# A change to a kernel

A Trainium2 kernel in raw Bass. Each change is traced through the code before it is run; then its result is given, and at the end why.

## The inputs

From the reference program:

~~~python
kernel_name = 'mk_recurrent_d1_jaxref_r4_5c8bf4'
~~~

The reference program's inputs, by name, type and shape:

~~~text
L0_attn_x: float32 [8, 512, 256]
L0_attn_W1q: float32 [256, 256]
L0_attn_b1q: float32 [256]
L0_attn_W2q: float32 [256, 256]
L0_attn_b2q: float32 [256]
L0_attn_W1k: float32 [256, 256]
L0_attn_b1k: float32 [256]
L0_attn_W2k: float32 [256, 256]
L0_attn_b2k: float32 [256]
L0_attn_W1v: float32 [256, 256]
L0_attn_b1v: float32 [256]
L0_attn_W2v: float32 [256, 256]
L0_attn_b2v: float32 [256]
L0_attn_ln_w: float32 [256]
L0_attn_ln_b: float32 [256]
L0_ffn_W1: float32 [1024, 256]
L0_ffn_b1: float32 [1024]
L0_ffn_W2: float32 [256, 1024]
L0_ffn_b2: float32 [256]
~~~

## The kernel

This version passes the check below. Parts that the changes do not touch are left out, as marked.

~~~python
import concourse.bass as bass
from concourse import mybir
from contextlib import ExitStack
FP32 = mybir.dt.float32
FP32R = mybir.dt.float32r
ALU = mybir.AluOpType
ACT = mybir.ActivationFunctionType
P = 128
B, T, C = 8, 512, 256
F = 4 * C
TT = T // P
CK = C // P
FT = F // P
EPS = 1e-5
INV_SCALE = 1.0 / float((C * T) ** 0.5)
LO_HI, HI_LO, HI_HI = ("lo", "hi"), ("hi", "lo"), ("hi", "hi")
FULL = (LO_HI, HI_LO, HI_HI)
AT_L1, AT_F1, AT_K, AT_D, AT_V, AT_Y0, AT_S, AT_Y1, AT_XT, AT_O = 0, 6, 14, 16, 17, 19, 20, 24, 26, 28
FILLS, BANKS = 32, 8
S_COLS = [T - j * P for j in range(TT)]
S_AT = [sum(S_COLS[:j]) for j in range(TT)]
COL_B1, COL_B2, COL_F1 = 0, 6, 10
ROW_B2V, ROW_F2, ROW_LNW, ROW_LNB = range(4)
WARM_UP = 14
RING = 7
def gated_block(nc, x, w_qkv, w1t, w2t, cols, rows, out):
    ctx = ExitStack()
    with ctx:
        def sb(name, shape, dt=FP32):
            return ctx.enter_context(nc.sbuf_tensor(name, shape, dt))
        def sem(name):
            return ctx.enter_context(nc.semaphore(name))
        ident = sb("ident", [P, P])
        ones = sb("ones", [P, P])
# ... lines 35 to 37 left out
        row = sb("row", [P, 4, C])
        w = {"hi": sb("w_hi", [P, 5, CK, C], FP32R), "lo": sb("w_lo", [P, 5, CK, C], FP32R)}
        z_bias = sb("z_bias", [P, CK])
        d_weight = sb("d_weight", [P, CK, 2], FP32R)
        d_const = sb("d_const", [P, 1])
        w1q = sb("w1q", [P, CK, F], FP32R)
        w2q = sb("w2q", [P, FT, C], FP32R)
        abs_sum = sb("abs_sum", [P, 2])
        thr = sb("thr", [P, 2])
        neg_thr = sb("neg_thr", [P, 2])
        x_all = sb("x_all", [P, B, TT, C])
        xn = sb("xn", [P, TT, C])
        y = sb("y", [P, TT, C])
        gw = sb("gw", [P, TT, C])
        v32 = sb("v32", [P, TT, C])
        v = {"hi": sb("v_hi", [P, TT, C], FP32R), "lo": sb("v_lo", [P, TT, C], FP32R)}
# ... lines 54 to 60 left out
        o_mean = sb("o_mean", [P, TT])
        o_var = sb("o_var", [P, TT])
        o_rstd = sb("o_rstd", [P, TT])
        xT = {"hi": sb("xT_hi", [P, CK, T], FP32R), "lo": sb("xT_lo", [P, CK, T], FP32R)}
        act32 = sb("act32", [P, RING, T])
        g = {"hi": sb("g_hi", [P, 6, T], FP32R), "lo": sb("g_lo", [P, 6, T], FP32R)}
        r = {"hi": sb("r_hi", [P, FT, T], FP32R), "lo": sb("r_lo", [P, FT, T], FP32R)}
        z = {"hi": sb("z_hi", [P, CK, T], FP32R), "lo": sb("z_lo", [P, CK, T], FP32R)}
        d_sum = sb("d_sum", [P, TT])
        d = sb("d", [P, TT])
        s32 = sb("s32", [P, sum(S_COLS)])
        s = {"hi": sb("s_hi", [P, sum(S_COLS)], FP32R), "lo": sb("s_lo", [P, sum(S_COLS)], FP32R)}
        bank = [ctx.enter_context(nc.psum_tensor(f"bank{n}", [P, T], FP32)) for n in range(BANKS)]
        raw1 = x_all[:, 3:5].rearrange("p a t c -> p (a t c)")
        raw2 = x_all[:, 1:3].rearrange("p a t c -> p (a t c)")
        raw_qkv = x_all[:, 5:8].rearrange("p a t c -> p (a t c)").rearrange("p (n k c) -> p n k c", n=6, k=CK)
        flags = s32[:, 0:F]
        abs_out = r["lo"][:, 0:4].rearrange("p a t -> p (a t)")
        x0_loaded = [sem(f"x0_loaded{h}") for h in range(2)]
        x_loaded, cols_loaded, rows_loaded = sem("x_loaded"), sem("cols_loaded"), sem("rows_loaded")
# ... lines 81 to 84 left out
        folded, fold_hi_made, fold_read = sem("folded"), sem("fold_hi_made"), sem("fold_read")
        abs_summed, gamma_summed, thr_made = sem("abs_summed"), sem("gamma_summed"), sem("thr_made")
        flags_made, w1_quantized, w2_quantized = sem("flags_made"), sem("w1_quantized"), sem("w2_quantized")
        x_stats_made, x_var_made, x_rstd_made, xn_made = (
            sem("x_stats_made"), sem("x_var_made"), sem("x_rstd_made"), sem("xn_made"))
        xT_summed, l1_summed, f1_summed, z_summed, d_summed, v_summed, y_summed, s_summed, o_summed = (
            sem(n) for n in ("xT_summed", "l1_summed", "f1_summed", "z_summed", "d_summed", "v_summed", "y_summed",
                             "s_summed", "o_summed"))
        l1_read, f1_read, d_read, v_read, y_read, s_read, o_read = (
            sem(n) for n in ("l1_read", "f1_read", "d_read", "v_read", "y_read", "s_read", "o_read"))
        xT_hi_made, xT_split = sem("xT_hi_made"), sem("xT_split")
        g_split, r_split = sem("g_split"), sem("r_split")
        z_hi_made, z_split, d_made = sem("z_hi_made"), sem("z_split"), sem("d_made")
        v_hi_made, v_split = sem("v_hi_made"), sem("v_split")
        s_hi_made, s_split = sem("s_hi_made"), sem("s_split")
        silu_made, gw_made, gb_part, gb_made = sem("silu_made"), sem("gw_made"), sem("gb_part"), sem("gb_made")
        o_stats_made, o_var_made, o_rstd_made = sem("o_stats_made"), sem("o_var_made"), sem("o_rstd_made")
        out_made, stored = sem("out_made"), sem("stored")
        STAGES = ((AT_L1, 6, l1_read, 6, 0), (AT_F1, FT, f1_read, FT, 0), (AT_K, 2, z_split, 2, 0),
                  (AT_D, 1, d_read, 1, 0), (AT_V, 2, v_read, 2, 0), (AT_Y0, 1, y_read, 3, 0),
                  (AT_S, TT, s_read, TT, 0), (AT_Y1, 2, y_read, 3, 1), (AT_XT, CK, xT_split, CK, CK),
                  (AT_O, TT, o_read, TT, 0))
        def reading_of(at):
# ... lines 108 to 112 left out
        def _(sp):
            def load_x(b):
                sp.dma_start(x_all[:, b], x[b].rearrange("(t p) c -> p t c", p=P)).then_inc(x_loaded, 16)
            def load_square(n):
                sp.dma_start(raw_qkv[:, n], w_qkv[n].rearrange("(k p) c -> p k c", p=P)).then_inc(qkv_loaded[n], 16)
            sp.dma_start(x_all[:, 0, 0:2], x[0, 0:2 * P].rearrange("(t p) c -> p t c", p=P)).then_inc(x0_loaded[0], 16)
            load_square(0)
            load_square(1)
            sp.dma_start(raw1.rearrange("p (k f) -> p k f", k=CK),
                         w1t.rearrange("(k p) f -> p k f", p=P)).then_inc(raw1_loaded, 16)
            load_square(2)
            sp.dma_start(raw2.rearrange("p (f c) -> p f c", f=FT),
                         w2t.rearrange("(f p) c -> p f c", p=P)).then_inc(raw2_loaded, 16)
            for n in range(3, 6):
                load_square(n)
            sp.wait_ge(w1_quantized, 2)
            sp.wait_ge(w2_quantized, 2)
            load_x(1)
            sp.wait_ge(w_split, 3)
            sp.wait_ge(w2v_split, 1)
            sp.wait_ge(folded, 2)
            with sp.Fori(2, B) as b:
                sp.wait_ge(x_loaded, 16 * b - 16)
                load_x(b)
            with sp.Fori(0, B) as b:
                for h in range(2):
                    sp.wait_ge(out_made, 2 * b + h + 1)
                    sp.dma_start(out[b, h * 2 * P:(h + 1) * 2 * P].rearrange("(t p) c -> p t c", p=P),
                                 x_all[:, b, 2 * h:2 * h + 2]).then_inc(stored, 16)
            sp.wait_ge(stored, 2 * 16 * B)
        @block.gpsimd
        def _(pool):
            nc.gpsimd.memset(ident[:], 0.0).then_inc(ident_zero, 1)
# ... lines 146 to 160 left out
            nc.gpsimd.tensor_tensor(w["lo"][:, 4], raw_qkv[:, 5], w["hi"][:, 4].bitcast(FP32),
                                    ALU.subtract).then_inc(w2v_split, 1)
            def batch(i, last=False):
                for m in range(6):
                    pool.wait_ge(l1_read, 6 * i + m + 1)
                    nc.gpsimd.tensor_tensor(g["lo"][:, m], act32[:, m], g["hi"][:, m].bitcast(FP32),
                                            ALU.subtract).then_inc(g_split, 1)
                if not last:
                    x_rstd_of(i + 1)
                pool.wait_ge(v_hi_made, i + 1)
                nc.gpsimd.tensor_tensor(v["lo"][:], v32[:], v["hi"][:].bitcast(FP32),
                                        ALU.subtract).then_inc(v_split, 1)
                def offset(h):
                    half = slice(2 * h, 2 * h + 2)
                    pool.wait_ge(gw_made, 2 * i + h + 1)
                    nc.gpsimd.tensor_tensor(y[:, half], y[:, half], row[:, ROW_LNB:ROW_LNB + 1].broadcast_to((P, 2, C)),
                                            ALU.mult).then_inc(gb_part, 1)
                    pool.wait_ge(gb_part, 2 * i + h + 1)
                    nc.gpsimd.tensor_tensor(x_all[:, i, half], x_all[:, i, half], y[:, half],
                                            ALU.add).then_inc(gb_made, 1)
                def o_rstd_of(h):
                    half = slice(2 * h, 2 * h + 2)
                    pool.wait_ge(o_var_made, 2 * i + h + 1)
                    nc.gpsimd.tensor_tensor(o_rstd[:, half], o_var[:, half], neg_half[:, half],
                                            ALU.pow).then_inc(o_rstd_made, 1)
                offset(0)
                o_rstd_of(0)
                offset(1)
                o_rstd_of(1)
            pool.wait_ge(rows_loaded, 16)
            batch(0)
            with pool.Fori(1, B - 1) as i:
                batch(i)
            batch(B - 1, last=True)
        @block.scalar
        def _(act):
            act.dma_start(x_all[:, 0, 2:4], x[0, 2 * P:T].rearrange("(t p) c -> p t c", p=P)).then_inc(x0_loaded[1], 16)
            act.dma_start(col[:], cols).then_inc(cols_loaded, 16)
            act.dma_start(row[:], rows.rearrange("(o r) c -> o r c", o=1).broadcast_to((P, 4, C))).then_inc(rows_loaded, 16)
            def weight_hi(n, raw):
                act.wait_ge(qkv_loaded[raw], 16)
                nc.scalar.copy(w["hi"][:, n], raw_qkv[:, raw]).then_inc(w_hi_made, 1)
# ... lines 203 to 207 left out
            def xT_hi(b):
                for k in range(CK):
                    act.wait_ge(xT_summed, 2 * b + k + 1)
                    nc.scalar.copy(xT["hi"][:, k], bank[(AT_XT + k) % BANKS][:]).then_inc(xT_hi_made, 1)
            weight_hi(0, 0)
            weight_hi(1, 1)
            xT_hi(0)
            abs_sum_of(0, raw1, raw1_loaded)
            weight_hi(2, 2)
            abs_sum_of(1, raw2, raw2_loaded)
            act.wait_ge(cols_loaded, 16)
            def batch(i, first=False, last=False):
                for m in range(6):
# ... lines 221 to 223 left out
                    b1 = col[:, COL_B1 + m:COL_B1 + m + 1]
                    nc.scalar.activation(g["hi"][:, m], bank[(AT_L1 + m) % BANKS][:], ACT.Gelu, bias=b1)
                    nc.scalar.activation(act32[:, m], bank[(AT_L1 + m) % BANKS][:], ACT.Gelu, bias=b1).then_inc(l1_read, 1)
                    if first and m == 3:
                        weight_hi(4, 5)
                        act.wait_ge(folded, 1)
                        nc.scalar.copy(w["hi"][:, 3].rearrange("p k c -> p (k c)"), bank[6][:]).then_inc(fold_hi_made, 1)
                for f in range(FT):
                    slot = (6 + f) % RING
                    act.wait_ge(f1_summed, 8 * i + f + 1)
# ... lines 234 to 249 left out
                                         bias=z_bias[:, k:k + 1]).then_inc(z_hi_made, 1)
                act.wait_ge(v_read, 2 * i + 2)
                nc.scalar.copy(v["hi"][:], v32[:]).then_inc(v_hi_made, 1)
                def silu(h, ready):
                    act.wait_ge(y_read, ready)
                    nc.scalar.activation(y[:, 2 * h:2 * h + 2], y[:, 2 * h:2 * h + 2], ACT.Silu).then_inc(silu_made, 1)
                silu(0, 3 * i + 1)
                for j in range(TT):
                    act.wait_ge(s_read, 4 * i + j + 1)
                    at = slice(S_AT[j], S_AT[j] + S_COLS[j])
                    nc.scalar.copy(s["hi"][:, at], s32[:, at]).then_inc(s_hi_made, 1)
                if not last:
                    xT_hi(i + 1)
                silu(1, 3 * i + 3)
            batch(0, first=True)
            with act.Fori(1, B - 1) as i:
                batch(i)
            batch(B - 1, last=True)
        @block.vector
        def _(dve):
            STEPS = TT + 5
            HALF_STEPS = 2 + 5
# ... lines 272 to 296 left out
            def xT_lo(b):
                for k in range(CK):
                    dve.wait_ge(xT_hi_made, 2 * b + k + 1)
                    nc.vector.tensor_tensor(xT["lo"][:, k], bank[(AT_XT + k) % BANKS][:],
                                            xT["hi"][:, k].bitcast(FP32), ALU.subtract).then_inc(xT_split, 1)
            x_statistics(0, first=True)
            x_normalise(0)
            def split_weight(n):
                dve.wait_ge(w_hi_made, n + 1)
                nc.vector.tensor_tensor(w["lo"][:, n], raw_qkv[:, n], w["hi"][:, n].bitcast(FP32),
                                        ALU.subtract).then_inc(w_split, 1)
            split_weight(0)
            split_weight(1)
            xT_lo(0)
            for n, raw, quant, done in ((0, raw1, w1q[:].rearrange("p a b -> p (a b)"), w1_quantized),
                                        (1, raw2, w2q[:].rearrange("p a b -> p (a b)"), w2_quantized)):
                dve.wait_ge(gamma_summed, n + 1)
                total = bank[4 + n][:, 0:1]
                nc.vector.tensor_scalar(thr[:, n:n + 1], total, 0.5 / (C * F), 0.5 * EPS,
                                        ALU.mult, ALU.add).then_inc(thr_made, 1)
                nc.vector.tensor_scalar(neg_thr[:, n:n + 1], total, -0.5 / (C * F), -0.5 * EPS,
# ... lines 318 to 325 left out
                    dve.wait_ge(flags_made, 2 * n + h + 1)
                    nc.vector.scalar_tensor_tensor(quant[:, part], raw[:, part], thr[:, n:n + 1], flags,
                                                   ALU.is_gt, ALU.subtract).then_inc(done, 1)
                if n == 0:
                    split_weight(2)
            dve.wait_ge(fold_hi_made, 1)
            nc.vector.tensor_tensor(w["lo"][:, 3].rearrange("p k c -> p (k c)"), bank[6][:],
                                    w["hi"][:, 3].rearrange("p k c -> p (k c)").bitcast(FP32),
                                    ALU.subtract).then_inc(fold_read, 1)
            dve.wait_ge(folded, 2)
            nc.vector.tensor_copy(z_bias[:], bank[7][:, 0:CK])
            nc.vector.tensor_copy(d_const[:], bank[7][:, 2 * CK:2 * CK + 1])
            nc.vector.tensor_copy(d_weight[:, :, 0], bank[7][:, CK:2 * CK]).then_inc(fold_hi_made, 1)
            dve.wait_ge(fold_hi_made, 2)
            nc.vector.tensor_tensor(d_weight[:, :, 1], bank[7][:, CK:2 * CK], d_weight[:, :, 0].bitcast(FP32),
                                    ALU.subtract).then_inc(fold_read, 1)
            dve.wait_ge(rows_loaded, 16)
            dve.wait_ge(cols_loaded, 16)
            dve.wait_ge(consts_made, 4)
            def batch(i, last=False):
# ... lines 346 to 349 left out
                    nc.vector.tensor_tensor(r["lo"][:, f], act32[:, (6 + f) % RING], r["hi"][:, f].bitcast(FP32),
                                            ALU.subtract).then_inc(r_split, 1)
# ... lines 352 to 355 left out
                    nc.vector.scalar_tensor_tensor(z["lo"][:, k], bank[(AT_K + k) % BANKS][:], z_bias[:, k:k + 1],
                                                   z["hi"][:, k].bitcast(FP32), ALU.add, ALU.subtract).then_inc(z_split, 1)
                dve.wait_ge(d_summed, i + 1)
                nc.vector.tensor_reduce(d_sum[:], bank[AT_D % BANKS][:, 0:2 * TT].rearrange("p (t e) -> p t e", e=2),
                                        mybir.AxisListType.X, ALU.add).then_inc(d_read, 1)
                dve.wait_ge(d_read, i + 1)
                nc.vector.tensor_scalar(d[:], d_sum[:], d_const[:, 0:1], None, ALU.add).then_inc(d_made, 1)
                for n in range(2):
                    dve.wait_ge(v_summed, 2 * i + n + 1)
                    nc.vector.tensor_tensor(v32[:, 2 * n:2 * n + 2],
# ... lines 366 to 368 left out
                def y_bias(at, t, tiles, ready):
                    dve.wait_ge(y_summed, ready)
                    nc.vector.tensor_tensor(y[:, t:t + tiles],
                                            bank[at % BANKS][:, 0:tiles * C].rearrange("p (t c) -> p t c", t=tiles),
                                            row[:, ROW_F2:ROW_F2 + 1].broadcast_to((P, tiles, C)),
                                            ALU.add).then_inc(y_read, 1)
                def gate(h):
                    half = slice(2 * h, 2 * h + 2)
                    dve.wait_ge(silu_made, 2 * i + h + 1)
                    nc.vector.tensor_tensor(gw[:, half], y[:, half], row[:, ROW_LNW:ROW_LNW + 1].broadcast_to((P, 2, C)),
                                            ALU.mult).then_inc(gw_made, 1)
                y_bias(AT_Y0, 0, 2, 3 * i + 1)
                dve.wait_ge(d_made, i + 1)
                def s_scale(j):
                    dve.wait_ge(s_summed, 4 * i + j + 1)
                    src = bank[(AT_S + j) % BANKS]
                    last_op = nc.vector.scalar_tensor_tensor(s32[:, S_AT[j]:S_AT[j] + P], src[:, 0:P], d[:, j:j + 1],
                                                             causal[:], ALU.add, ALU.mult)
                    if S_COLS[j] > P:
                        last_op = nc.vector.tensor_scalar(s32[:, S_AT[j] + P:S_AT[j] + S_COLS[j]], src[:, P:S_COLS[j]],
                                                          d[:, j:j + 1], INV_SCALE, ALU.add, ALU.mult)
                    last_op.then_inc(s_read, 1)
                def s_lo(j):
                    dve.wait_ge(s_hi_made, 4 * i + j + 1)
                    at = slice(S_AT[j], S_AT[j] + S_COLS[j])
                    nc.vector.tensor_tensor(s["lo"][:, at], s32[:, at], s["hi"][:, at].bitcast(FP32),
                                            ALU.subtract).then_inc(s_split, 1)
                s_scale(0)
                for j in range(1, TT):
                    s_scale(j)
                    s_lo(j - 1)
                s_lo(TT - 1)
                gate(0)
                y_bias(AT_Y1, 2, 1, 3 * i + 2)
                y_bias(AT_Y1 + 1, 3, 1, 3 * i + 3)
                if not last:
                    xT_lo(i + 1)
                gate(1)
                for h in range(2):
                    for t in (2 * h, 2 * h + 1):
                        dve.wait_ge(o_summed, 4 * i + t + 1)
                        nc.vector.bn_stats(o_stats[:, t], bank[(AT_O + t) % BANKS][:, 0:C]).then_inc(o_stats_made, 1)
                    aggregate(o_stats, o_part, o_mean, o_var, o_stats_made, HALF_STEPS * (2 * i + h) + 2, o_var_made,
                              slice(2 * h, 2 * h + 2))
                    for t in (2 * h, 2 * h + 1):
                        nc.vector.scalar_tensor_tensor(gw[:, t], bank[(AT_O + t) % BANKS][:, 0:C], o_mean[:, t:t + 1],
                                                       gw[:, t], ALU.subtract, ALU.mult).then_inc(o_read, 1)
                for h in range(2):
                    dve.wait_ge(o_rstd_made, 2 * i + h + 1)
                    dve.wait_ge(gb_made, 2 * i + h + 1)
                    dve.wait_ge(o_read, 4 * i + 2 * h + 2)
                    for t in (2 * h, 2 * h + 1):
                        last_op = nc.vector.scalar_tensor_tensor(x_all[:, i, t], gw[:, t], o_rstd[:, t:t + 1],
                                                                 x_all[:, i, t], ALU.mult, ALU.add)
                    last_op.then_inc(out_made, 1)
            batch(0)
            with dve.Fori(1, B - 1) as i:
                batch(i)
            batch(B - 1, last=True)
        @block.tensor
        def _(pe):
            def claim(i, at, first=False):
                read, per_batch, count = reading_of((at - BANKS) % FILLS)
                if at >= BANKS:
                    pe.wait_ge(read, per_batch * i + count)
                elif not first:
                    pe.wait_ge(read, per_batch * (i - 1) + count)
                elif read is xT_split:
                    pe.wait_ge(read, count - CK)
                return bank[at % BANKS]
            def transpose_x(i, b, first=False):
                for k in range(CK):
                    dst = bank[(AT_XT + k) % BANKS] if first else claim(i, AT_XT + k)
                    pe.wait_ge(xn_made, 4 * b + 4)
                    for t in range(TT):
                        last = nc.tensor.transpose(dst[:, t * P:(t + 1) * P], xn[:, t, k * P:(k + 1) * P], ident[:])
                    last.then_inc(xT_summed, 1)
            pe.wait_ge(consts_made, 4)
            for _ in range(WARM_UP):
                nc.tensor.matmul(bank[7][:, 0:P], ones[:], ident[:], start=True, stop=True)
            transpose_x(0, 0, first=True)
            def split_product(dst, pairs):
                for n, (a, b) in enumerate(pairs):
                    last = nc.tensor.matmul(dst, a, b, start=(n == 0), stop=(n == len(pairs) - 1))
                return last
            def fold_weights():
                for n in (3, 4):
                    pe.wait_ge(qkv_loaded[n], 16)
                pe.wait_ge(cols_loaded, 16)
                w2qT, w2kT = raw_qkv[:, 3], raw_qkv[:, 4]
                b2q, b2k = col[:, COL_B2:COL_B2 + CK], col[:, COL_B2 + CK:COL_B2 + 2 * CK]
                for n in range(CK):
                    last = split_product(bank[6][:, n * C:(n + 1) * C],
                                         [(w2kT[:, k, n * P:(n + 1) * P], w2qT[:, k]) for k in range(CK)])
                last.then_inc(folded, 1)
                for n in range(CK):
                    split_product(bank[7][:, n:n + 1],
                                  [(w2qT[:, k, n * P:(n + 1) * P], b2k[:, k:k + 1]) for k in range(CK)])
                    split_product(bank[7][:, CK + n:CK + n + 1],
                                  [(w2kT[:, k, n * P:(n + 1) * P], b2q[:, k:k + 1]) for k in range(CK)])
                split_product(bank[7][:, 2 * CK:2 * CK + 1],
                              [(b2q[:, k:k + 1].broadcast_to((P, P)), b2k[:, k:k + 1])
                               for k in range(CK)]).then_inc(folded, 1)
            def ffn_out(i, at, tiles):
                dst = claim(i, at)
                for n, t in enumerate(tiles):
                    last = split_product(dst[:, n * C:(n + 1) * C],
                                         [(r[part][:, f, t * P:(t + 1) * P], w2q[:, f])
                                          for part in ("lo", "hi") for f in range(FT)])
                last.then_inc(y_summed, 1)
            def batch(i, first=False, last=False):
                pe.wait_ge(xT_split, 2 * i + 2)
                for m in range(6):
                    if first:
                        pe.wait_ge(w_split, m // 2 + 1)
                    dst = claim(i, AT_L1 + m, first)
                    h = slice((m % 2) * P, (m % 2 + 1) * P)
                    split_product(dst[:], [(w[a][:, m // 2, k, h], xT[b][:, k])
                                           for a, b in FULL for k in range(CK)]).then_inc(l1_summed, 1)
                    if first and m in (1, 2):
                        pe.wait_ge(abs_summed, m)
                        nc.tensor.matmul(bank[3 + m][:, 0:1], ones[:], abs_sum[:, m - 1:m],
                                         start=True, stop=True).then_inc(gamma_summed, 1)
                    if first and m == 3:
                        fold_weights()
                        pe.wait_ge(thr_made, 4)
                if first:
                    pe.wait_ge(w1_quantized, 2)
                    pe.wait_ge(fold_read, 2)
                for f in range(FT):
                    dst = claim(i, AT_F1 + f, first)
                    split_product(dst[:], [(w1q[:, k, f * P:(f + 1) * P], xT[part][:, k])
                                           for part in ("lo", "hi") for k in range(CK)]).then_inc(f1_summed, 1)
                pe.wait_ge(g_split, 6 * i + 4)
                for n in range(CK):
                    dst = claim(i, AT_K + n)
                    h = slice(n * P, (n + 1) * P)
                    split_product(dst[:], [(w[a][:, 3, k, h], g[b][:, 2 + k])
                                           for a, b in FULL for k in range(CK)]).then_inc(z_summed, 1)
                dst = claim(i, AT_D)
                for t in range(TT):
                    done = split_product(dst[:, 2 * t:2 * t + 2],
                                         [(g[a][:, 2 + k, t * P:(t + 1) * P], d_weight[:, k])
                                          for a in ("lo", "hi") for k in range(CK)])
                done.then_inc(d_summed, 1)
                pe.wait_ge(g_split, 6 * i + 6)
                if first:
                    pe.wait_ge(w2v_split, 1)
# ... lines 517 to 530 left out
                    split_product(dst[:, 0:S_COLS[j]], [(z[a][:, k, j * P:(j + 1) * P], g[b][:, k, j * P:T])
                                                        for a, b in FULL for k in range(CK)]).then_inc(s_summed, 1)
                ffn_out(i, AT_Y1, (2,))
                ffn_out(i, AT_Y1 + 1, (3,))
                if not last:
                    transpose_x(i, i + 1)
                pe.wait_ge(v_split, i + 1)
                for t in range(TT):
                    pe.wait_ge(s_split, 4 * i + t + 1)
                    dst = claim(i, AT_O + t)
                    split_product(dst[:, 0:C], [(s[a][:, S_AT[j] + (t - j) * P:S_AT[j] + (t - j + 1) * P], v[b][:, j])
                                                for a, b in FULL for j in range(t + 1)]).then_inc(o_summed, 1)
            batch(0, first=True)
            with pe.Fori(1, B - 1) as i:
                batch(i)
            batch(B - 1, last=True)
def kernel(**inputs):
# ... lines 548 to 565 left out
    aps = {n: nc.dram_tensor(f"in_{n}", a.shape, FP32, kind="ExternalInput").ap() for n, a in arrays.items()}
    out = nc.dram_tensor("out", (B, T, C), FP32, kind="ExternalOutput").ap()
# ... lines 568 to 572 left out
~~~

## The check

Each version is built for the chip and then run in the instruction-level simulator with its race detector on. The run must end, and the outputs must be finite and agree with the reference within bounds. A version can fail by a data race, a semaphore race, a deadlock, NaN or inf, wrong values, a read of memory that it has not written, or a refusal by the build. The simulator fills memory that was never written with NaN and refuses most reads of bytes that still belong to an earlier tile.

## Change 1, to the kernel above

~~~diff
--- before.py
+++ after.py
@@ -13,8 +13,7 @@
 FT = F // P
 EPS = 1e-5
 INV_SCALE = 1.0 / float((C * T) ** 0.5)
-LO_HI, HI_LO, HI_HI = ("lo", "hi"), ("hi", "lo"), ("hi", "hi")
-FULL = (LO_HI, HI_LO, HI_HI)
+FULL = (("hi", "hi"), ("lo", "hi"), ("hi", "lo"))
 AT_L1, AT_F1, AT_K, AT_D, AT_V, AT_Y0, AT_S, AT_Y1, AT_XT, AT_O = 0, 6, 14, 16, 17, 19, 20, 24, 26, 28
 FILLS, BANKS = 32, 8
 S_COLS = [T - j * P for j in range(TT)]
@@ -38,7 +37,7 @@
         row = sb("row", [P, 4, C])
         w = {"hi": sb("w_hi", [P, 5, CK, C], FP32R), "lo": sb("w_lo", [P, 5, CK, C], FP32R)}
         z_bias = sb("z_bias", [P, CK])
-        d_weight = sb("d_weight", [P, CK, 2], FP32R)
+        d_weight = {"hi": sb("d_weight_hi", [P, CK, P], FP32R), "lo": sb("d_weight_lo", [P, CK, P], FP32R)}
         d_const = sb("d_const", [P, 1])
         w1q = sb("w1q", [P, CK, F], FP32R)
         w2q = sb("w2q", [P, FT, C], FP32R)
@@ -66,11 +65,14 @@
         g = {"hi": sb("g_hi", [P, 6, T], FP32R), "lo": sb("g_lo", [P, 6, T], FP32R)}
         r = {"hi": sb("r_hi", [P, FT, T], FP32R), "lo": sb("r_lo", [P, FT, T], FP32R)}
         z = {"hi": sb("z_hi", [P, CK, T], FP32R), "lo": sb("z_lo", [P, CK, T], FP32R)}
-        d_sum = sb("d_sum", [P, TT])
+        d_masked = sb("d_masked", [P, P])
         d = sb("d", [P, TT])
         s32 = sb("s32", [P, sum(S_COLS)])
         s = {"hi": sb("s_hi", [P, sum(S_COLS)], FP32R), "lo": sb("s_lo", [P, sum(S_COLS)], FP32R)}
         bank = [ctx.enter_context(nc.psum_tensor(f"bank{n}", [P, T], FP32)) for n in range(BANKS)]
+        GAMMA = (bank[4][:, 0:1], bank[7][:, T - 1:T])
+        FOLD_Z, FOLD_D = bank[7][:, 2 * P:2 * P + CK], bank[7][:, 2 * P + CK:2 * P + CK + 1]
+        FOLD_DW = bank[7][:, 0:2 * P].rearrange("p (k m) -> p k m", k=CK)
         raw1 = x_all[:, 3:5].rearrange("p a t c -> p (a t c)")
         raw2 = x_all[:, 1:3].rearrange("p a t c -> p (a t c)")
         raw_qkv = x_all[:, 5:8].rearrange("p a t c -> p (a t c)").rearrange("p (n k c) -> p n k c", n=6, k=CK)
@@ -94,14 +96,15 @@
             sem(n) for n in ("l1_read", "f1_read", "d_read", "v_read", "y_read", "s_read", "o_read"))
         xT_hi_made, xT_split = sem("xT_hi_made"), sem("xT_split")
         g_split, r_split = sem("g_split"), sem("r_split")
-        z_hi_made, z_split, d_made = sem("z_hi_made"), sem("z_split"), sem("d_made")
+        z_hi_made, z_split = sem("z_hi_made"), sem("z_split")
         v_hi_made, v_split = sem("v_hi_made"), sem("v_split")
         s_hi_made, s_split = sem("s_hi_made"), sem("s_split")
         silu_made, gw_made, gb_part, gb_made = sem("silu_made"), sem("gw_made"), sem("gb_part"), sem("gb_made")
         o_stats_made, o_var_made, o_rstd_made = sem("o_stats_made"), sem("o_var_made"), sem("o_rstd_made")
         out_made, stored = sem("out_made"), sem("stored")
+        o_normalised, o_weighted, gated = sem("o_normalised"), sem("o_weighted"), sem("gated")
         STAGES = ((AT_L1, 6, l1_read, 6, 0), (AT_F1, FT, f1_read, FT, 0), (AT_K, 2, z_split, 2, 0),
-                  (AT_D, 1, d_read, 1, 0), (AT_V, 2, v_read, 2, 0), (AT_Y0, 1, y_read, 3, 0),
+                  (AT_D, 1, d_read, TT, TT - 1), (AT_V, 2, v_read, 2, 0), (AT_Y0, 1, y_read, 3, 0),
                   (AT_S, TT, s_read, TT, 0), (AT_Y1, 2, y_read, 3, 1), (AT_XT, CK, xT_split, CK, CK),
                   (AT_O, TT, o_read, TT, 0))
         def reading_of(at):
@@ -120,11 +123,11 @@
             load_square(1)
             sp.dma_start(raw1.rearrange("p (k f) -> p k f", k=CK),
                          w1t.rearrange("(k p) f -> p k f", p=P)).then_inc(raw1_loaded, 16)
-            load_square(2)
+            for n in range(2, 5):
+                load_square(n)
             sp.dma_start(raw2.rearrange("p (f c) -> p f c", f=FT),
                          w2t.rearrange("(f p) c -> p f c", p=P)).then_inc(raw2_loaded, 16)
-            for n in range(3, 6):
-                load_square(n)
+            load_square(5)
             sp.wait_ge(w1_quantized, 2)
             sp.wait_ge(w2_quantized, 2)
             load_x(1)
@@ -134,12 +137,17 @@
             with sp.Fori(2, B) as b:
                 sp.wait_ge(x_loaded, 16 * b - 16)
                 load_x(b)
-            with sp.Fori(0, B) as b:
-                for h in range(2):
-                    sp.wait_ge(out_made, 2 * b + h + 1)
-                    sp.dma_start(out[b, h * 2 * P:(h + 1) * 2 * P].rearrange("(t p) c -> p t c", p=P),
-                                 x_all[:, b, 2 * h:2 * h + 2]).then_inc(stored, 16)
-            sp.wait_ge(stored, 2 * 16 * B)
+            def store(b, t, tiles, ready):
+                sp.wait_ge(out_made, ready)
+                sp.dma_start(out[b, t * P:(t + tiles) * P].rearrange("(t p) c -> p t c", p=P),
+                             x_all[:, b, t:t + tiles]).then_inc(stored, 16)
+            with sp.Fori(0, B - 1) as b:
+                store(b, 0, 2, 2 * b + 1)
+                store(b, 2, 2, 2 * b + 2)
+            store(B - 1, 0, 2, 2 * B - 1)
+            store(B - 1, 2, 1, 2 * B)
+            store(B - 1, 3, 1, 2 * B + 1)
+            sp.wait_ge(stored, 16 * (2 * B + 1))
         @block.gpsimd
         def _(pool):
             nc.gpsimd.memset(ident[:], 0.0).then_inc(ident_zero, 1)
@@ -170,23 +178,28 @@
                 pool.wait_ge(v_hi_made, i + 1)
                 nc.gpsimd.tensor_tensor(v["lo"][:], v32[:], v["hi"][:].bitcast(FP32),
                                         ALU.subtract).then_inc(v_split, 1)
-                def offset(h):
-                    half = slice(2 * h, 2 * h + 2)
-                    pool.wait_ge(gw_made, 2 * i + h + 1)
-                    nc.gpsimd.tensor_tensor(y[:, half], y[:, half], row[:, ROW_LNB:ROW_LNB + 1].broadcast_to((P, 2, C)),
+                def offset(t, tiles, n):
+                    part = slice(t, t + tiles)
+                    pool.wait_ge(gw_made, 2 * i + n)
+                    nc.gpsimd.tensor_tensor(y[:, part], y[:, part], row[:, ROW_LNB:ROW_LNB + 1].broadcast_to((P, tiles, C)),
                                             ALU.mult).then_inc(gb_part, 1)
-                    pool.wait_ge(gb_part, 2 * i + h + 1)
-                    nc.gpsimd.tensor_tensor(x_all[:, i, half], x_all[:, i, half], y[:, half],
+                    pool.wait_ge(gb_part, 2 * i + n)
+                    nc.gpsimd.tensor_tensor(x_all[:, i, part], x_all[:, i, part], y[:, part],
                                             ALU.add).then_inc(gb_made, 1)
                 def o_rstd_of(h):
                     half = slice(2 * h, 2 * h + 2)
                     pool.wait_ge(o_var_made, 2 * i + h + 1)
                     nc.gpsimd.tensor_tensor(o_rstd[:, half], o_var[:, half], neg_half[:, half],
                                             ALU.pow).then_inc(o_rstd_made, 1)
-                offset(0)
+                offset(0, 2, 1)
+                offset(2, 1 if last else 2, 2)
                 o_rstd_of(0)
-                offset(1)
                 o_rstd_of(1)
+                if last:
+                    pool.wait_ge(o_normalised, 1)
+                    nc.gpsimd.tensor_tensor(gw[:, TT - 1], gw[:, TT - 1], row[:, ROW_LNW], ALU.mult).then_inc(o_weighted, 1)
+                    pool.wait_ge(o_weighted, 1)
+                    nc.gpsimd.tensor_tensor(gw[:, TT - 1], gw[:, TT - 1], row[:, ROW_LNB], ALU.add).then_inc(o_weighted, 1)
             pool.wait_ge(rows_loaded, 16)
             batch(0)
             with pool.Fori(1, B - 1) as i:
@@ -196,7 +209,6 @@
         def _(act):
             act.dma_start(x_all[:, 0, 2:4], x[0, 2 * P:T].rearrange("(t p) c -> p t c", p=P)).then_inc(x0_loaded[1], 16)
             act.dma_start(col[:], cols).then_inc(cols_loaded, 16)
-            act.dma_start(row[:], rows.rearrange("(o r) c -> o r c", o=1).broadcast_to((P, 4, C))).then_inc(rows_loaded, 16)
             def weight_hi(n, raw):
                 act.wait_ge(qkv_loaded[raw], 16)
                 nc.scalar.copy(w["hi"][:, n], raw_qkv[:, raw]).then_inc(w_hi_made, 1)
@@ -211,6 +223,7 @@
                     nc.scalar.copy(xT["hi"][:, k], bank[(AT_XT + k) % BANKS][:]).then_inc(xT_hi_made, 1)
             weight_hi(0, 0)
             weight_hi(1, 1)
+            act.dma_start(row[:], rows.rearrange("(o r) c -> o r c", o=1).broadcast_to((P, 4, C))).then_inc(rows_loaded, 16)
             xT_hi(0)
             abs_sum_of(0, raw1, raw1_loaded)
             weight_hi(2, 2)
@@ -224,10 +237,11 @@
                     b1 = col[:, COL_B1 + m:COL_B1 + m + 1]
                     nc.scalar.activation(g["hi"][:, m], bank[(AT_L1 + m) % BANKS][:], ACT.Gelu, bias=b1)
                     nc.scalar.activation(act32[:, m], bank[(AT_L1 + m) % BANKS][:], ACT.Gelu, bias=b1).then_inc(l1_read, 1)
+                    if first and m == 1:
+                        act.wait_ge(folded, 1)
+                        nc.scalar.copy(w["hi"][:, 3].rearrange("p k c -> p (k c)"), bank[6][:]).then_inc(fold_hi_made, 1)
                     if first and m == 3:
                         weight_hi(4, 5)
-                        act.wait_ge(folded, 1)
-                        nc.scalar.copy(w["hi"][:, 3].rearrange("p k c -> p (k c)"), bank[6][:]).then_inc(fold_hi_made, 1)
                 for f in range(FT):
                     slot = (6 + f) % RING
                     act.wait_ge(f1_summed, 8 * i + f + 1)
@@ -250,17 +264,20 @@
                                          bias=z_bias[:, k:k + 1]).then_inc(z_hi_made, 1)
                 act.wait_ge(v_read, 2 * i + 2)
                 nc.scalar.copy(v["hi"][:], v32[:]).then_inc(v_hi_made, 1)
-                def silu(h, ready):
+                def silu(t, tiles, ready):
                     act.wait_ge(y_read, ready)
-                    nc.scalar.activation(y[:, 2 * h:2 * h + 2], y[:, 2 * h:2 * h + 2], ACT.Silu).then_inc(silu_made, 1)
-                silu(0, 3 * i + 1)
+                    nc.scalar.activation(y[:, t:t + tiles], y[:, t:t + tiles], ACT.Silu).then_inc(silu_made, 1)
+                silu(0, 2, 3 * i + 1)
                 for j in range(TT):
                     act.wait_ge(s_read, 4 * i + j + 1)
                     at = slice(S_AT[j], S_AT[j] + S_COLS[j])
                     nc.scalar.copy(s["hi"][:, at], s32[:, at]).then_inc(s_hi_made, 1)
                 if not last:
                     xT_hi(i + 1)
-                silu(1, 3 * i + 3)
+                    silu(2, 2, 3 * i + 3)
+                else:
+                    silu(2, 1, 3 * i + 2)
+                    silu(3, 1, 3 * i + 3)
             batch(0, first=True)
             with act.Fori(1, B - 1) as i:
                 batch(i)
@@ -308,10 +325,8 @@
             split_weight(0)
             split_weight(1)
             xT_lo(0)
-            for n, raw, quant, done in ((0, raw1, w1q[:].rearrange("p a b -> p (a b)"), w1_quantized),
-                                        (1, raw2, w2q[:].rearrange("p a b -> p (a b)"), w2_quantized)):
+            def quantise(n, raw, quant, total, done):
                 dve.wait_ge(gamma_summed, n + 1)
-                total = bank[4 + n][:, 0:1]
                 nc.vector.tensor_scalar(thr[:, n:n + 1], total, 0.5 / (C * F), 0.5 * EPS,
                                         ALU.mult, ALU.add).then_inc(thr_made, 1)
                 nc.vector.tensor_scalar(neg_thr[:, n:n + 1], total, -0.5 / (C * F), -0.5 * EPS,
@@ -326,19 +341,20 @@
                     dve.wait_ge(flags_made, 2 * n + h + 1)
                     nc.vector.scalar_tensor_tensor(quant[:, part], raw[:, part], thr[:, n:n + 1], flags,
                                                    ALU.is_gt, ALU.subtract).then_inc(done, 1)
-                if n == 0:
-                    split_weight(2)
+            quantise(0, raw1, w1q[:].rearrange("p a b -> p (a b)"), GAMMA[0], w1_quantized)
+            split_weight(2)
             dve.wait_ge(fold_hi_made, 1)
             nc.vector.tensor_tensor(w["lo"][:, 3].rearrange("p k c -> p (k c)"), bank[6][:],
                                     w["hi"][:, 3].rearrange("p k c -> p (k c)").bitcast(FP32),
                                     ALU.subtract).then_inc(fold_read, 1)
             dve.wait_ge(folded, 2)
-            nc.vector.tensor_copy(z_bias[:], bank[7][:, 0:CK])
-            nc.vector.tensor_copy(d_const[:], bank[7][:, 2 * CK:2 * CK + 1])
-            nc.vector.tensor_copy(d_weight[:, :, 0], bank[7][:, CK:2 * CK]).then_inc(fold_hi_made, 1)
+            nc.vector.tensor_copy(z_bias[:], FOLD_Z)
+            nc.vector.tensor_copy(d_const[:], FOLD_D)
+            nc.vector.tensor_copy(d_weight["hi"][:], FOLD_DW).then_inc(fold_hi_made, 1)
             dve.wait_ge(fold_hi_made, 2)
-            nc.vector.tensor_tensor(d_weight[:, :, 1], bank[7][:, CK:2 * CK], d_weight[:, :, 0].bitcast(FP32),
+            nc.vector.tensor_tensor(d_weight["lo"][:], FOLD_DW, d_weight["hi"][:].bitcast(FP32),
                                     ALU.subtract).then_inc(fold_read, 1)
+            quantise(1, raw2, w2q[:].rearrange("p a b -> p (a b)"), GAMMA[1], w2_quantized)
             dve.wait_ge(rows_loaded, 16)
             dve.wait_ge(cols_loaded, 16)
             dve.wait_ge(consts_made, 4)
@@ -356,10 +372,9 @@
                     nc.vector.scalar_tensor_tensor(z["lo"][:, k], bank[(AT_K + k) % BANKS][:], z_bias[:, k:k + 1],
                                                    z["hi"][:, k].bitcast(FP32), ALU.add, ALU.subtract).then_inc(z_split, 1)
                 dve.wait_ge(d_summed, i + 1)
-                nc.vector.tensor_reduce(d_sum[:], bank[AT_D % BANKS][:, 0:2 * TT].rearrange("p (t e) -> p t e", e=2),
-                                        mybir.AxisListType.X, ALU.add).then_inc(d_read, 1)
-                dve.wait_ge(d_read, i + 1)
-                nc.vector.tensor_scalar(d[:], d_sum[:], d_const[:, 0:1], None, ALU.add).then_inc(d_made, 1)
+                for t in range(TT):
+                    nc.vector.scalar_tensor_tensor(d_masked[:], bank[AT_D % BANKS][:, t * P:(t + 1) * P], d_const[:, 0:1],
+                                                   ident[:], ALU.add, ALU.mult, accum_out=d[:, t:t + 1]).then_inc(d_read, 1)
                 for n in range(2):
                     dve.wait_ge(v_summed, 2 * i + n + 1)
                     nc.vector.tensor_tensor(v32[:, 2 * n:2 * n + 2],
@@ -372,13 +387,13 @@
                                             bank[at % BANKS][:, 0:tiles * C].rearrange("p (t c) -> p t c", t=tiles),
                                             row[:, ROW_F2:ROW_F2 + 1].broadcast_to((P, tiles, C)),
                                             ALU.add).then_inc(y_read, 1)
-                def gate(h):
-                    half = slice(2 * h, 2 * h + 2)
-                    dve.wait_ge(silu_made, 2 * i + h + 1)
-                    nc.vector.tensor_tensor(gw[:, half], y[:, half], row[:, ROW_LNW:ROW_LNW + 1].broadcast_to((P, 2, C)),
+                def gate(t, tiles, n):
+                    part = slice(t, t + tiles)
+                    dve.wait_ge(silu_made, 2 * i + n)
+                    nc.vector.tensor_tensor(gw[:, part], y[:, part], row[:, ROW_LNW:ROW_LNW + 1].broadcast_to((P, tiles, C)),
                                             ALU.mult).then_inc(gw_made, 1)
                 y_bias(AT_Y0, 0, 2, 3 * i + 1)
-                dve.wait_ge(d_made, i + 1)
+                dve.wait_ge(d_read, 4 * i + 4)
                 def s_scale(j):
                     dve.wait_ge(s_summed, 4 * i + j + 1)
                     src = bank[(AT_S + j) % BANKS]
@@ -398,29 +413,53 @@
                     s_scale(j)
                     s_lo(j - 1)
                 s_lo(TT - 1)
-                gate(0)
+                gate(0, 2, 1)
                 y_bias(AT_Y1, 2, 1, 3 * i + 2)
-                y_bias(AT_Y1 + 1, 3, 1, 3 * i + 3)
                 if not last:
+                    y_bias(AT_Y1 + 1, 3, 1, 3 * i + 3)
                     xT_lo(i + 1)
-                gate(1)
-                for h in range(2):
+                    gate(2, 2, 2)
+                else:
+                    gate(2, 1, 2)
+                def statistics(h):
                     for t in (2 * h, 2 * h + 1):
                         dve.wait_ge(o_summed, 4 * i + t + 1)
                         nc.vector.bn_stats(o_stats[:, t], bank[(AT_O + t) % BANKS][:, 0:C]).then_inc(o_stats_made, 1)
                     aggregate(o_stats, o_part, o_mean, o_var, o_stats_made, HALF_STEPS * (2 * i + h) + 2, o_var_made,
                               slice(2 * h, 2 * h + 2))
-                    for t in (2 * h, 2 * h + 1):
+                def centre(tiles):
+                    for t in tiles:
                         nc.vector.scalar_tensor_tensor(gw[:, t], bank[(AT_O + t) % BANKS][:, 0:C], o_mean[:, t:t + 1],
                                                        gw[:, t], ALU.subtract, ALU.mult).then_inc(o_read, 1)
-                for h in range(2):
+                def finish(tiles, h):
                     dve.wait_ge(o_rstd_made, 2 * i + h + 1)
                     dve.wait_ge(gb_made, 2 * i + h + 1)
-                    dve.wait_ge(o_read, 4 * i + 2 * h + 2)
-                    for t in (2 * h, 2 * h + 1):
+                    dve.wait_ge(o_read, 4 * i + tiles[-1] + 1)
+                    for t in tiles:
                         last_op = nc.vector.scalar_tensor_tensor(x_all[:, i, t], gw[:, t], o_rstd[:, t:t + 1],
                                                                  x_all[:, i, t], ALU.mult, ALU.add)
                     last_op.then_inc(out_made, 1)
+                statistics(0)
+                centre((0, 1))
+                statistics(1)
+                if not last:
+                    centre((2, 3))
+                    finish((0, 1), 0)
+                    finish((2, 3), 1)
+                else:
+                    centre((2,))
+                    t = TT - 1
+                    dve.wait_ge(o_rstd_made, 2 * i + 2)
+                    nc.vector.tensor_scalar(gw[:, t], bank[(AT_O + t) % BANKS][:, 0:C], o_mean[:, t:t + 1],
+                                            o_rstd[:, t:t + 1], ALU.subtract, ALU.mult).then_inc(o_normalised, 1)
+                    finish((0, 1), 0)
+                    finish((2,), 1)
+                    y_bias(AT_Y1 + 1, t, 1, 3 * i + 3)
+                    dve.wait_ge(silu_made, 2 * i + 3)
+                    dve.wait_ge(o_weighted, 2)
+                    nc.vector.tensor_tensor(y[:, t], y[:, t], gw[:, t], ALU.mult).then_inc(gated, 1)
+                    dve.wait_ge(gated, 1)
+                    nc.vector.tensor_tensor(x_all[:, i, t], x_all[:, i, t], y[:, t], ALU.add).then_inc(out_made, 1)
             batch(0)
             with dve.Fori(1, B - 1) as i:
                 batch(i)
@@ -436,9 +475,17 @@
                 elif read is xT_split:
                     pe.wait_ge(read, count - CK)
                 return bank[at % BANKS]
-            def transpose_x(i, b, first=False):
+            def transpose_x0():
+                for t in range(TT):
+                    pe.wait_ge(xn_made, t + 1)
+                    for k in range(CK):
+                        last = nc.tensor.transpose(bank[(AT_XT + k) % BANKS][:, t * P:(t + 1) * P],
+                                                   xn[:, t, k * P:(k + 1) * P], ident[:])
+                        if t == TT - 1:
+                            last.then_inc(xT_summed, 1)
+            def transpose_x(i, b):
                 for k in range(CK):
-                    dst = bank[(AT_XT + k) % BANKS] if first else claim(i, AT_XT + k)
+                    dst = claim(i, AT_XT + k)
                     pe.wait_ge(xn_made, 4 * b + 4)
                     for t in range(TT):
                         last = nc.tensor.transpose(dst[:, t * P:(t + 1) * P], xn[:, t, k * P:(k + 1) * P], ident[:])
@@ -446,9 +493,11 @@
             pe.wait_ge(consts_made, 4)
             for _ in range(WARM_UP):
                 nc.tensor.matmul(bank[7][:, 0:P], ones[:], ident[:], start=True, stop=True)
-            transpose_x(0, 0, first=True)
-            def split_product(dst, pairs):
+            transpose_x0()
+            def split_product(dst, pairs, before_low=None):
                 for n, (a, b) in enumerate(pairs):
+                    if before_low and n == len(pairs) - CK:
+                        pe.wait_ge(*before_low)
                     last = nc.tensor.matmul(dst, a, b, start=(n == 0), stop=(n == len(pairs) - 1))
                 return last
             def fold_weights():
@@ -462,13 +511,15 @@
                                          [(w2kT[:, k, n * P:(n + 1) * P], w2qT[:, k]) for k in range(CK)])
                 last.then_inc(folded, 1)
                 for n in range(CK):
-                    split_product(bank[7][:, n:n + 1],
-                                  [(w2qT[:, k, n * P:(n + 1) * P], b2k[:, k:k + 1]) for k in range(CK)])
-                    split_product(bank[7][:, CK + n:CK + n + 1],
-                                  [(w2kT[:, k, n * P:(n + 1) * P], b2q[:, k:k + 1]) for k in range(CK)])
-                split_product(bank[7][:, 2 * CK:2 * CK + 1],
-                              [(b2q[:, k:k + 1].broadcast_to((P, P)), b2k[:, k:k + 1])
-                               for k in range(CK)]).then_inc(folded, 1)
+                    split_product(FOLD_DW[:, n], [(w2kT[:, k, n * P:(n + 1) * P], b2q[:, k:k + 1].broadcast_to((P, P)))
+                                                  for k in range(CK)])
+                    split_product(FOLD_Z[:, n:n + 1], [(w2qT[:, k, n * P:(n + 1) * P], b2k[:, k:k + 1])
+                                                       for k in range(CK)])
+                split_product(FOLD_D, [(b2q[:, k:k + 1].broadcast_to((P, P)), b2k[:, k:k + 1])
+                                       for k in range(CK)]).then_inc(folded, 1)
+            def sum_partitions(n):
+                pe.wait_ge(abs_summed, n + 1)
+                nc.tensor.matmul(GAMMA[n], ones[:], abs_sum[:, n:n + 1], start=True, stop=True).then_inc(gamma_summed, 1)
             def ffn_out(i, at, tiles):
                 dst = claim(i, at)
                 for n, t in enumerate(tiles):
@@ -477,25 +528,27 @@
                                           for part in ("lo", "hi") for f in range(FT)])
                 last.then_inc(y_summed, 1)
             def batch(i, first=False, last=False):
-                pe.wait_ge(xT_split, 2 * i + 2)
+                pe.wait_ge(xT_hi_made, 2 * i + 2)
                 for m in range(6):
                     if first:
                         pe.wait_ge(w_split, m // 2 + 1)
                     dst = claim(i, AT_L1 + m, first)
                     h = slice((m % 2) * P, (m % 2 + 1) * P)
                     split_product(dst[:], [(w[a][:, m // 2, k, h], xT[b][:, k])
-                                           for a, b in FULL for k in range(CK)]).then_inc(l1_summed, 1)
-                    if first and m in (1, 2):
-                        pe.wait_ge(abs_summed, m)
-                        nc.tensor.matmul(bank[3 + m][:, 0:1], ones[:], abs_sum[:, m - 1:m],
-                                         start=True, stop=True).then_inc(gamma_summed, 1)
+                                           for a, b in FULL for k in range(CK)],
+                                  (xT_split, 2 * i + 2) if m == 0 else None).then_inc(l1_summed, 1)
+                    if first and m == 2:
+                        sum_partitions(0)
                     if first and m == 3:
                         fold_weights()
-                        pe.wait_ge(thr_made, 4)
+                        pe.wait_ge(thr_made, 2)
                 if first:
+                    sum_partitions(1)
                     pe.wait_ge(w1_quantized, 2)
                     pe.wait_ge(fold_read, 2)
                 for f in range(FT):
+                    if first and f == 1:
+                        pe.wait_ge(thr_made, 4)
                     dst = claim(i, AT_F1 + f, first)
                     split_product(dst[:], [(w1q[:, k, f * P:(f + 1) * P], xT[part][:, k])
                                            for part in ("lo", "hi") for k in range(CK)]).then_inc(f1_summed, 1)
@@ -505,12 +558,8 @@
                     h = slice(n * P, (n + 1) * P)
                     split_product(dst[:], [(w[a][:, 3, k, h], g[b][:, 2 + k])
                                            for a, b in FULL for k in range(CK)]).then_inc(z_summed, 1)
-                dst = claim(i, AT_D)
-                for t in range(TT):
-                    done = split_product(dst[:, 2 * t:2 * t + 2],
-                                         [(g[a][:, 2 + k, t * P:(t + 1) * P], d_weight[:, k])
-                                          for a in ("lo", "hi") for k in range(CK)])
-                done.then_inc(d_summed, 1)
+                split_product(claim(i, AT_D)[:], [(d_weight[a][:, k], g[b][:, 2 + k])
+                                                  for a, b in FULL for k in range(CK)]).then_inc(d_summed, 1)
                 pe.wait_ge(g_split, 6 * i + 6)
                 if first:
                     pe.wait_ge(w2v_split, 1)
@@ -531,8 +580,8 @@
                     split_product(dst[:, 0:S_COLS[j]], [(z[a][:, k, j * P:(j + 1) * P], g[b][:, k, j * P:T])
                                                         for a, b in FULL for k in range(CK)]).then_inc(s_summed, 1)
                 ffn_out(i, AT_Y1, (2,))
-                ffn_out(i, AT_Y1 + 1, (3,))
                 if not last:
+                    ffn_out(i, AT_Y1 + 1, (3,))
                     transpose_x(i, i + 1)
                 pe.wait_ge(v_split, i + 1)
                 for t in range(TT):
@@ -540,6 +589,8 @@
                     dst = claim(i, AT_O + t)
                     split_product(dst[:, 0:C], [(s[a][:, S_AT[j] + (t - j) * P:S_AT[j] + (t - j + 1) * P], v[b][:, j])
                                                 for a, b in FULL for j in range(t + 1)]).then_inc(o_summed, 1)
+                if last:
+                    ffn_out(i, AT_Y1 + 1, (3,))
             batch(0, first=True)
             with pe.Fori(1, B - 1) as i:
                 batch(i)
~~~

### Trace

1. The diff in order:
 - `FULL` is reordered.
 - `d_weight` becomes two [P, CK, P] buffers; `d_masked` replaces `d_sum`.
 - `GAMMA`, `FOLD_Z`, `FOLD_D` and `FOLD_DW` name parts of banks 4 and 7.
 - `d_made` goes; `o_normalised`, `o_weighted` and `gated` arrive; the AT_D stage counts four reads.
 - SP reorders its loads and splits the last stores. Pool offsets by tile and scales tile 3 of the last batch. Activation moves the row DMA and the fold copy and splits the last `silu`.
 - Vector splits `quantise` around the fold, forms `d` with `accum_out`, and handles the last tile 3 separately.
 - PE has `transpose_x0`, `before_low`, `sum_partitions`, a one-product D stage, and a late last `ffn_out`.

2. Space. Large buffers in bytes per partition: ident, ones and row 5120; w 20480; w1q and w2q 16384; x_all 32768; xn, y, gw and v32 16384; v 8192; xT 8192; act32 14336; g 24576; r 32768; z 8192; s32 and s 15360. That is 202752. The new d_weight and d_masked bring 205312, against about 212992. The hidden declarations are not summed; growth is only about 2.5 KiB.

3. Does `before_low` cover every read of `xT["lo"]`? The pairs are w/xT hi-hi, lo-hi, hi-lo, six matmuls in all. The wait falls at n = 4, and n = 4, 5 are the first to read xT lo. `xT_hi_made` of 2i+2 covers the first four. Later m follow on the same PE queue, so this holds.

4. Stage D. One product fills bank 0 with 512 columns, and every row m holds the same sum because `FOLD_DW[:, n]` has equal columns. Vector adds `d_const`, multiplies by `ident` and accumulates, so partition p of tile t gets token t*P+p. `ident` is covered by `consts_made` 4. The four writes to `d_masked` are on one engine, and their value is never read. `d_read` reaches 4i+4 before `s_scale`; the AT_D row gives per-batch 4 and offset 3, which by the pattern of the other rows is count 4 (reading_of is hidden). The next user of bank 0 is fill 24.

5. First-batch startup, deadlock question. Activation after m = 1 waits `folded` 1. PE reaches the fold after m = 0..3, which need `w_split` 2, `xT_split`, `abs_summed` 1 and loads, none of them an `l1_read`. PE then waits `thr_made` 2, from `quantise(0)`, fed by `gamma_summed` 1 issued after m = 2. m = 4 needs `w_split` 3, which comes after `quantise(0)`. `sum_partitions(1)` needs `abs_summed` 2, made before Activation's batch. `quantise(1)` follows. No cycle is visible.

6. Does w2q reach `ffn_out` finished? `quantise(1)` now follows `fold_read` 2, so that wait no longer covers it. The r lo operands come from Vector's batch code, which follows `quantise(1)`; the hidden PE lines 517 to 530 would hold the corresponding waits. Nothing printed breaks this.

7. Bank 4 and `GAMMA[0]`: the matmul follows m = 2, Vector reads the total, and PE waits `thr_made` 2 before m = 4 writes bank 4. Ordered.

8. Bank 7 and `GAMMA[1] = bank7[:, T - 1:T]`. `fold_weights` fills columns 0..258 of bank 7 and raises `folded` to 2. Vector then runs `tensor_copy(z_bias[:], FOLD_Z)`, the `FOLD_D` copy, the `FOLD_DW` copy and the subtraction, all reading bank 7, and only the last raises `fold_read` to 2. Meanwhile PE passes `thr_made` 2 and `w_split` 3, both raised before those reads, runs m = 4 and 5 in banks 4 and 5, and calls `sum_partitions(1)`. Its only wait is `pe.wait_ge(abs_summed, n + 1)`, an Activation count. `pe.wait_ge(fold_read, 2)` stands after that call. Is there another chain? `w_split` 3 comes from `split_weight(2)`, which precedes the fold reads; no m = 5 wait names Vector afterwards. None exists.

9. Consequence. The bytes differ: column 511 against columns 0..258, and start=True clears bits without touching data. The Trainium skill's PSUM page states that a TensorE write and a VectorE read in one bank and quadrant collide even at disjoint columns, and that guarding must be by bank. Before the change the totals lay in banks 4 and 5, away from the fold results. After `w_split` 3 Vector has one 512-column subtraction and four shorter instructions; PE has twelve 512-column matmuls. The two spans may miss each other in time, but no semaphore keeps them apart.

10. f = 1 is guarded: `thr_made` 4 precedes the F1 write to bank 7.

11. Last batch. Vector's `gw_made` reaches 2i+2 and Pool waits 2i+1 and 2i+2. `silu_made` reaches 2i+3, with its `y_read` waits 3i+1, 3i+2 and 3i+3. The late fill 25 claims bank 1 by a `v_read`; no later fill wants it. Tile 3: (o-mean)*rstd, times LNW, plus LNB, times silu, plus x, which equals the former formula. `o_weighted` 2 and `gated` 1 separate the steps. `out_made` ends at 17 and the stores wait 15, 16, 17; `stored` ends at 16*17. Correct.

12. `transpose_x0` waits `xn_made` t+1; x_normalise is hidden, so its per-tile order is not checked. Both banks signal at t = 3. Pool's `offset(2, ...)` before `o_rstd_of(0)` waits only on `gate`, which Vector issues before `statistics`, and on Pool's own multiply, so it closes.

13. Weighing: values, counts and progress hold on the printed lines. The one open place is the unordered PE write to bank 7 beside Vector's fold reads. A check that orders accesses by bank should report it; one that compares only bytes, or actual time, may let it go. The forecast is a bank conflict, with real doubt.

Verdict before the run: it fails with a data race (chance of passing: 49 in 100).

### Result

The version failed with a data race.

~~~text
PsumBankConflict: PSUM bank conflict (core 0): DVE READ(bank7) and the earlier PE WRITE(bank7) both use PSUM bank 7, partitions 0-31, and nothing orders them: the earlier instruction is PE instruction #74 and engine DVE is only synchronized with PE instructions through #61.
Prior Instruction I-1261 :  PE Matmult wait:S[abs_summed]>=2 out=[dt.float32@bank7_set+511:[[512, 128], [1, 1]]] in=[dt.float32@abs_sum_set+1:[[2, 128], [1, 1]], dt.float32@ones_set:[[128, 128], [1, 128]]] start_tensor_calc=True stop_tensor_calc=True tile_size=(128, 128) tile_position=(0, 0)  update:S[gamma_summed]++1
Current Instruction I-664 : DVE TensorCopy wait:S[folded]>=2 out=[dt.float32@z_bias_set:[[2, 128], [1, 2]]] in=[dt.float32@bank7_set+256:[[512, 128], [1, 2]]] 
~~~

## Trying a fix

Step 8 found this: matmul I-1261, waiting only for abs_summed 2, writes bank7+511 through GAMMA[1], unordered with TensorCopy I-664's read of bank7+256 (FOLD_Z). The call sum_partitions(1) must follow fold_read 2; moving it keeps the new bank layout.

~~~diff
--- before.py
+++ after.py
@@ -544,7 +544,7 @@
                         pe.wait_ge(thr_made, 2)
                 if first:
-                    sum_partitions(1)
                     pe.wait_ge(w1_quantized, 2)
                     pe.wait_ge(fold_read, 2)
+                    sum_partitions(1)
                 for f in range(FT):
                     if first and f == 1:
~~~

The last fold subtraction raises fold_read to 2, so all four Vector reads of bank 7 precede the matmul. No cycle arises: the fold needs only folded and fold_hi_made, and quantise(1), which needs gamma_summed 2, comes after it. The total is still guarded, by thr_made 4 before f = 1. Counts and space stay unchanged. The remaining risk is a later fault hidden by this one, perhaps in the D stage or the last batch's tile 3; a pass is likely. Chance of passing: 82 in 100.

The patched version failed with a data race.

~~~text
RaceCondition: Single-core race (core 0)
WRITE(d_masked) without proper synchronization with prior op WRITE(d_masked) which is DVE instruction #61, but this WRITE is only synchronized with DVE instructions through #47.
Prior Instruction I-724 : DVE TensorScalarPtr wait:S[d_summed]>=1 out=[dt.float32@d_masked_set:[[128, 128], [1, 128]], dt.float32@d_set:[[4, 128], [1, 1]]] in=[dt.float32@bank0_set:[[512, 128], [1, 128]], dt.float32@d_const_set:[[1, 128], [1, 1]], dt.float32@ident_set:[[128, 128], [1, 128]]] op0=AluOpType.add reverse0=False op1=AluOpType.mult reverse1=False apply_transpose=False is_tensor_scalar_addr=False is_scalar_tensor_tensor=True is_tensor_tensor_scan=False negate_second_output=False  update:S[d_read]++1
[cut]
~~~

### A second try, on top of the first

The bank 7 conflict is gone; the first cause was right, and a fault it hid now shows. The message, which is cut, names two writes of d_masked on Vector. I-724, instruction #61, raises d_read; the later write is synchronized only through #47. In the D loop all four scalar_tensor_tensor calls write the whole of d_masked after one wait, d_summed i+1, and nothing makes one wait for the write before it. Step 4 took one engine as order enough. The change's single scratch d_masked set this off. Each call for t above 0 needs d_read 4i+t; t = 0 of a later batch is covered by the earlier d_read wait before s_scale. Four scratch slices would also do, but would add 1536 bytes per partition. The last batch's printed rewrites of gw and y already wait.

~~~diff
--- before.py
+++ after.py
@@ -374,4 +374,6 @@
                 dve.wait_ge(d_summed, i + 1)
                 for t in range(TT):
+                    if t > 0:
+                        dve.wait_ge(d_read, 4 * i + t)
                     nc.vector.scalar_tensor_tensor(d_masked[:], bank[AT_D % BANKS][:, t * P:(t + 1) * P], d_const[:, 0:1],
                                                    ident[:], ALU.add, ALU.mult, accum_out=d[:, t:t + 1]).then_inc(d_read, 1)
~~~

Before tile t of batch i, exactly 4i+t increments of d_read have been issued, all by earlier Vector instructions, so each wait can be met and covers the previous write of d_masked. The later wait for 4i+4 and the AT_D count of four stay as they are. Space is unchanged. What remains is a further fault in the last batch or in left-out lines, such as the wait for w2q; that is the less likely outcome. Chance of passing: 82 in 100.

The patched version passed the check.

The pass confirms both patches together; the second was not tested alone, and the patched version was not run on a chip. It cures both faults. "The fold needs only folded and fold_hi_made" is too narrow: Vector's queue first passes `quantise(0)` and `split_weight(2)`, but neither needs `gamma_summed` 2. No printed line reads `d_masked`, so the second patch orders its writes as the check asks and is not shown to change an output.

## Why change 1 failed

By the Trainium skill's PSUM page, two engines in one bank and quadrant need ordering even at disjoint columns. Before the change the totals lay in banks 4 and 5, away from the fold results.

The second rule, from the check's message: Vector's queue alone does not order two overlapping SBUF writes for the check; a wait or an explicit drain must cover the earlier one. Formerly `tensor_reduce` wrote `d_sum` once per batch.

On a chip a bank overlap would raise `PSUM_COLLISION` and could give wrong fold values; whether the instructions overlap in time is not run.

The trace in hindsight. Step 8 decided the first fault: the result confirms it and settles step 13's doubt, since the check goes by bank and ordering. Step 4 was wrong to close the four writes to `d_masked` on "are on one engine"; the run after the first patch reported them as a race. So step 13's "The one open place" was false as well: there were two. That nothing printed reads `d_masked` did not excuse its unordered writes in this check. Recounted: 202752 and 205312 bytes, columns 0..258, twelve matmuls, stores at 15, 16, 17 and `stored` 16*17 all hold. Steps 4, 6 and 12 leaned on left-out lines: reading_of, PE's batch, x_normalise. Steps 7 and 10 and the first try also rest on the left-out end of the `neg_thr` instruction: the printed `thr` lines raise `thr_made` only to 2, so the other two increments must come from there.

To carry over. When a small result is moved into another PSUM bank, list every read or write of any column of that bank by another engine in the same quadrants, and find a wait that orders each with the new write. A wait on earlier reads that the writing engine makes only after its write does not count. When a loop on Vector writes one SBUF scratch buffer several times, find a wait or an explicit drain that covers each write before the next, even if nothing reads the buffer.
